# A change to a kernel

A Trainium2 kernel in raw Bass. Each change is traced through the code before it is run; then its result is given, and at the end why.

## The inputs

From the reference program:

~~~python
kernel_name = 'mk_conv_preact_d2_conv_nchw128_1a9ae1'
~~~

The reference program's inputs, by name, type and shape:

~~~text
x: float32 [16, 128, 64, 64]
L0_conv_g_pos: float32 [3, 128, 128, 3, 3]
L0_conv_g_neg: float32 [3, 128, 128, 3, 3]
L0_conv_bias: float32 [128]
L0_conv_input_factor: float32 []
L0_conv_output_factor: float32 []
L1_conv_Wq: float32 [64, 128]
L1_conv_Wk: float32 [64, 128]
L1_conv_Wv: float32 [64, 128]
L1_conv_B: float32 [64, 64]
L1_conv_Wm: float32 [128, 64]
~~~

## The kernel

This version passes the check below. Parts that the changes do not touch are left out, as marked.

~~~python
from contextlib import ExitStack
import concourse.bass as bass
from concourse import mybir
ALU = mybir.AluOpType
ACT = mybir.ActivationFunctionType
F32 = mybir.dt.float32
F16 = mybir.dt.float16
I16 = mybir.dt.int16
P = 128
B, H, W = 16, 64, 64
NP = 3
IC = 64
GROUP = 4
EPS = 1e-5
ROWS = 16
NG = H // ROWS
PX = ROWS * W
# ... lines 18 to 29 left out
Z_ACT = (18, 25, 35, 41)
KV_DVE = (22, 33, 40, 46)
SUMS_DVE = (24, 35, 42, 49)
Z_POOL = (18, 25, 35, 42)
ADD_POOL = (35, 42, 49, 59)
TAIL = {"KV_PE": (20, 26, 32, 36), "SUMS_PE": (22, 28, 34, 38), "MIX_PE": (26, 32, 36, 39),
        "KV_ACT": (20, 26, 32, 36), "SUMS_ACT": (22, 28, 34, 43), "MIX_ACT": (26, 32, 36, 46), "Z_ACT": (18, 23, 29, 35),
        "KV_DVE": (21, 27, 33, 36), "SUMS_DVE": (23, 29, 35, 44), "Z_POOL": (18, 23, 29, 35), "ADD_POOL": (27, 33, 37, 48)}
X_STATS = (0, 2, 4, 6)
X_SPREAD = 9
X_GROUP = 14
X_MOMENTS = 15
COMBINE = (20, 0)
DOUBLE = (17, 35)
# ... lines 44 to 50 stand in the diff
LEVEL = (17, 19, 20, 24)
QUANTISE = (18, 20, 21, 25)
SQUARE = (19, 21, 24, 26)
CUBIC = (20, 22, 27, 33)
TRANSFORM = (26, 29, 3, 11)
HIGH = (30, 32, 6, 14)
LAST_ORDER = (("keys_values", 0), ("keys_values", 1), ("sums", 0), ("keys_values", 2), ("sums", 1),
              ("keys_values", 3), ("queries", 0), ("sums", 2), ("queries", 1), ("sums", 3), ("queries", 2),
              ("mix", 0), ("queries", 3), ("mix", 1), ("mix", 2), ("mix", 3))
LEVELS = 127.0
C = 0.6 / LEVELS
ALPHA = 0.1 * C * C
WSCALE = 64.0
STEP = 2.0 ** -8
# ... lines 65 to 69 left out
def conv_layers_kernel(nc, x, g_pos, g_neg, bias, in_factor, out_factor, Wq, Wk, Wv, Bm, Wm, out):
# ... lines 71 to 75 left out
    with ctx:
        def sb(name, shape, dt=F32):
            return ctx.enter_context(nc.sbuf_tensor(name, shape, dt))
        def sem(name):
            return ctx.enter_context(nc.semaphore(name))
        xr = [sb(f"xr{i}", [P, H * W]) for i in range(RING)]
        f = sb("f", [P, H + 2, W])
        T = sb("T", [P, 2, 3, H // 4, 2, W], F16)
        shared = sb("shared", [P, NP * 4 * 3 * P + 4 * 3 * P])
        y2 = [shared[:, k * PX:(k + 1) * PX] for k in range(2)]
        pieces = [shared[:, 4 * PX + k * HALF:4 * PX + (k + 1) * HALF] for k in range(4)]
        t32 = sb("t32", [P, 3, TILES, 2, W])
        WH = sb("WH", [P, NP, 3, PRODUCTS, P], F16)
        WL = sb("WL", [P, NP, 3, PRODUCTS, P], F16)
        q16 = [sb(f"q16{i}", [P, PX], I16) for i in range(2)]
        m2 = sb("m2", [P, 2, HALF])
        duo = sb("duo", [P, 3, HALF])
        duo_flat = duo[:, :, :].rearrange("p a n -> p (a n)")
        delta = duo_flat[:, 0:PX].rearrange("p (t k c) -> p t k c", k=4, c=W)
        ab = duo_flat[:, PX:PX + HALF].rearrange("p (t e c) -> p t e c", e=2, c=W)
        uall = sb("uall", [P, NP, HPX], I16)
        u = [uall[:, i, :] for i in range(NP)]
        junk = sb("junk", [P, PX], F16)
        zf = pieces[3]
        q32 = pieces[3]
        z32 = sb("z32", [P, PX])
        last_t = T[:, :, :, :, :, :].rearrange("p a b c d e -> p (a b c d e)")
        last_f = f[:, :, :].rearrange("p r w -> p (r w)").bitcast(F16)
        def work(name, dt, size):
            first = sb(name, [P, size], dt) if dt == F16 else pieces[("ek", "ekv", "rec").index(name)]
            half_words = size * (2 if dt == F32 else 1)
            out = [first[:, :] if dt == F16 else first]
            src, at = (last_f, free_f) if name == "rec" else (last_t, free_t)
            for k in range(1, NG):
                piece = src[:, at[0]:at[0] + half_words]
                out.append(piece.bitcast(F32) if dt == F32 else piece)
                at[0] += half_words
            return out
        free_t, free_f = [0], [0]
        zh = work("zh", F16, PX)
        zl = work("zl", F16, PX)
        ek = work("ek", F32, HALF)
        ekv = work("ekv", F32, HALF)
        rec = work("rec", F32, HALF)
        def two(name, shape):
# ... lines 121 to 126 stand in the diff
        hst = sb("hst", [P, NG, 6])
        hmv = sb("hmv", [P, 2])
        hch = sb("hch", [P, 1])
        gin = two("gin", [P, GROUP + 1])
        gst = two("gst", [P, 6])
        gmv = two("gmv", [P, 2])
        gv = two("gv", [P, 1])
        rs = two("rs", [P, 1])
        sc1 = sb("sc1", [P, 1])
        bi1 = sb("bi1", [P, 1])
        bi2 = sb("bi2", [P, 1])
        wqkv = [sb(f"wqkv{i}", [P, 3 * IC], F16) for i in range(2)]
        eb2 = sb("eb2", [P, P])
        wmf = sb("wmf", [P, P])
        ident = sb("ident", [P, P])
        gsum = sb("gsum", [P, P])
        mask = sb("mask", [P, GROUP])
        mask_made = sem("mask_made")
        mhalf = sb("mhalf", [P, 1])
        bcol = sb("bcol", [P, 1])
        inf = sb("inf", [P, 1])
        outf = sb("outf", [P, 1])
        fin = sb("fin", [P, 1])
# ... lines 150 to 154 left out
        eye4 = sb("eye4", [P, P])
        wqk_in, wv_in, bm_in, wm_in = (xr[3][:, NP * CK + n * P:NP * CK + (n + 1) * P] for n in range(4))
        A = [ctx.enter_context(nc.psum_tensor(f"A{i}", [P, 2, HALF], F32)) for i in range(2)]
        low_pair = ctx.enter_context(nc.psum_tensor("B", [P, 2, HALF], F32))
# ... lines 159 to 202 left out
        biased = sem("biased")
        first_done = sem("first_done")
        tail_part = sem("tail_part")
        tail_stats = sem("tail_stats")
        tail_moments = sem("tail_moments")
        leveled = sem("leveled")
        quantised = sem("quantised")
        squared = sem("squared")
        f_ready = sem("f_ready")
        delta_made = sem("delta_made")
        ab_made = sem("ab_made")
        t_ready = sem("t_ready")
        th_ready = sem("th_ready")
        tl_ready = sem("tl_ready")
# ... lines 217 to 222 stand in the diff
        grouped = [sem("grouped0"), sem("grouped1")]
        gstats = [sem("gstats0"), sem("gstats1")]
        gmean = [sem("gmean0"), sem("gmean1")]
        gvar = [sem("gvar0"), sem("gvar1")]
        pool_step = [sem("pool_step0"), sem("pool_step1")]
        scale_made = sem("scale_made")
        scale_ready = sem("scale_ready")
        z_scale = sem("z_scale")
        zf_ready = sem("zf_ready")
        z_made = sem("z_made")
        zl_ready = sem("zl_ready")
        zh_ready = sem("zh_ready")
        last_zf = sem("last_zf")
        last_zl = sem("last_zl")
# ... lines 237 to 253 left out
        def waits_apart(eng, *waits):
            values = [v if isinstance(v, int) else eng.to_reg(v) for _, v in waits]
            eng.wait_ge(consts_made, 1)
            for (s, _), v in zip(waits, values):
                eng.wait_ge(s, v)
# ... lines 259 to 270 left out
        def nth(image, per_image, m, back=0):
            return image * per_image + (m + 1 - back * per_image)
# ... lines 273 to 275 left out
        def second(name, p, slot, images):
            prev2, prev = images[:2]
            last = B - 1 if isinstance(p, int) and p >= B - 1 else None
            if prev2:
                table = TAIL if last and p - 2 == B - 2 else STEADY
# ... lines 281 to 283 left out
            if prev and (images[2] or not last):
                table = TAIL if last and p - 1 == B - 2 else STEADY
# ... lines 286 to 289 left out
        def phases(eng, phase):
# ... lines 291 to 294 left out
            with eng.Fori(2 + RING, B - 5, RING) as p:
                for k in range(RING):
                    phase(p + k, (2 + k) % RING, (True, True, True, True))
            phase(B - 2, (B - 2) % RING, (True, True, True, True))
            phase(B - 1, (B - 1) % RING, (True, True, True, False))
            phase(B, B % RING, (True, True, False, False))
        @block.sync
        def _(sp):
# ... lines 303 to 306 left out
            def store(image, m, k):
                if isinstance(image, int) and image == B - 1:
# ... lines 309 to 334 left out
            for g in range(NG):
                sp.wait_ge(stats_in[0], g + 1)
                load(1, 1, g)
            def phase(p, m, images):
                prev2, prev, cur, nxt = images
# ... lines 340 to 342 left out
                if isinstance(p, int) and p == 0:
                    sp.wait_ge(w_turned, 9)
                    sp.wait_ge(sums_made, NP)
                if isinstance(p, int) and p == 1:
                    sp.wait_ge(w_diff, NP)
                    sp.wait_ge(small_turned, 1)
                if nxt and not (isinstance(p, int) and p + 2 >= B):
                    for g in range(NG):
                        sp.wait_ge(stats_in[0], nth(p + 1, NG, g))
# ... lines 352 to 354 left out
                if prev and cur:
# ... lines 356 to 360 left out
            for k in range(NG):
                sp.wait_ge(stored[k], 16 * B)
        @block.tensor
        def _(pe):
# ... lines 365 to 384 left out
            def taps(bank, plane, parity, h, j, fresh):
                pair, e = PLACE[j]
                tiles = slice(2 * h * TILES, 2 * (h + 1) * TILES)
                out = bank.rearrange("p (t w) -> p t w", w=W)
                for y, lo, hi in ((1, 0, W), (0, 1, W), (2, 0, W - 1)):
# ... lines 390 to 396 left out
            def others_read(p, slots, images):
                prev2, prev, cur, nxt = images
                for slot in slots:
                    if slot == X_GROUP and nxt:
                        pe.wait_ge(gvar[0], nth(p + 1, 1, 0))
                    if slot == X1_GROUP and prev:
# ... lines 403 to 412 left out
            def middle(p, parity, n, j, images):
                prev2, prev, cur, nxt = images
                h, i = divmod(n, NP)
                if j == 2:
# ... lines 417 to 419 left out
                    if not prev and h == 0:
                        pe.wait_ge(w_done, 3 * (i + 1))
                    if prev or n:
# ... lines 423 to 425 left out
                    elif prev:
                        earlier = (not (isinstance(p, int) and p <= 2), prev2, True, True)
                        others_read(p - 1, range(SLOTS - 6, SLOTS), earlier)
                if j == 1 and (prev or n >= 2):
# ... lines 430 to 443 left out
            def group_stats(which, image):
                pe.wait_ge(spread[which], nth(image, 1, 0))
                nc.tensor.matmul(low_pair[:, which, 0:GROUP + 1], gsum[:, :], gin[which][:, :],
# ... lines 447 to 459 left out
            def keys_values(image, k, w):
                pe.wait_ge(zh_ready, nth(image, NG, k))
                if isinstance(image, int) and image == 0 and k == 0:
                    pe.wait_ge(small_done, 1)
                if w:
                    pe.wait_ge(rounded, STEPS * B)
                project(banks[w][0], 1, w, (0, 1))
                project(banks[w][1], 2, w, (0, 1))
                if isinstance(image, int) and image == B - 1 and k % 2 == 0:
                    pe.wait_ge(last_zl, k // 2 + 1)
                elif isinstance(image, int) and image == B - 1:
# ... lines 471 to 475 left out
            def numerator_denominator(image, k, w):
                waits_apart(pe, (ekv_ready, nth(image, NG, k)))
# ... lines 478 to 525 left out
            def phase(p, m, images):
                prev2, prev, cur, nxt = images
                for slot in range(SLOTS):
# ... lines 529 to 531 left out
                    if place >= 4 and n == 0 and prev and cur:
# ... lines 533 to 538 left out
                    if not prev and slot in (2, 3, 4, 8, 9, 10):
                        turn_weights(1 + slot // 6, place - 2)
                    if not prev and slot == 13:
                        turn_small()
                    if slot == X_GROUP and nxt:
# ... lines 544 to 546 left out
                    if slot == X1_GROUP and prev:
# ... lines 548 to 571 left out
        def _(act):
# ... lines 573 to 577 left out
            def small_weights():
                act.wait_ge(small_turned, 1)
                nc.scalar.activation(wqkv[0][:, :], L[0][:, 0:3 * IC], ACT.Identity, scale=WSCALE)
                nc.scalar.activation(wmf[:, :], L[1][:, P:2 * P], ACT.Identity, scale=WSCALE).then_inc(small_high, 1)
# ... lines 582 to 585 left out
            def level(image, m, q):
# ... lines 587 to 589 left out
                if not (isinstance(image, int) and image == 0 and q < 2):
                    act.wait_ge(f_ready, nth(image, NG, q - 2))
                nc.scalar.activation(q16[b][:, :], xr[m][:, q * PX:(q + 1) * PX], ACT.Identity,
                                     bias=bi1[:, :], scale=sc1[:, :]).then_inc(leveled, 1)
            def cubic(image, q):
                b = q % 2
                act.wait_ge(quantised, nth(image, NG, q))
                if not (isinstance(image, int) and image == 0):
                    act.wait_ge(t_ready, nth(image, NG, min(q + 1, NG - 1), 1))
                nc.scalar.activation(f_rows(q), integers(q), ACT.Square, scale=ROOT
                                     ).then_inc(squared, 1)
            def rows_high(image, parity, g):
                act.wait_ge(t_ready, nth(image, NG, g))
                if not (isinstance(image, int) and image == 0):
# ... lines 604 to 607 left out
            def head_stats_x(q):
                act.wait_ge(loaded[q], 16)
                if q == 0:
                    nc.scalar.activation(shift[0][:, :], xr[0][:, 0:1], ACT.Identity, scale=-1.0).then_inc(shifted[0], 1)
                    act.wait_ge(shifted[0], 1)
                else:
                    act.wait_ge(stats_in[0], q)
                for k, func in enumerate((ACT.Identity, ACT.Square)):
                    if k:
                        act.wait_ge(passed[0], q + 2)
                    nc.scalar.activation(junk[:, :], xr[0][:, q * PX:(q + 1) * PX], func, bias=shift[0][:, :],
                                         accum_out=moments[0][:, k, q:q + 1]
                                         ).then_inc(stats_in[0] if k else passed[0], 2)
            def first_scaled():
                d = tap_weights(0)
                act.wait_ge(w_diff, 1)
                for k in range(2):
                    nc.scalar.activation(parts[:, k], d[:, 1 + k], ACT.Identity, scale=-CSCALE / 6
                                         ).then_inc(first_parts, 1)
            def channel_stats(which, src, image, q, before):
                if q == 0:
                    if not (isinstance(image, int) and image == 0):
                        act.wait_ge(spread[which], nth(image, 1, 0, 1))
                    nc.scalar.activation(shift[which][:, :], src[:, 0:1], ACT.Identity, scale=-1.0
                                         ).then_inc(shifted[which], 1)
                    act.wait_ge(shifted[which], nth(image, 1, 0))
                if before:
                    act.wait_ge(stats_in[before[0]], nth(before[1], NG, before[2]))
                for k, func in enumerate((ACT.Identity, ACT.Square)):
                    if k:
                        act.wait_ge(passed[which], nth(image, NG, q))
                    nc.scalar.activation(junk[:, :], src[:, q * PX:(q + 1) * PX], func, bias=shift[which][:, :],
                                         accum_out=moments[which][:, k, q:q + 1]
                                         ).then_inc(stats_in[which] if k else passed[which], 1)
# ... lines 642 to 647 left out
            def last_stats(m):
                act.wait_ge(tail_part, 3)
                act.wait_ge(stats_in[1], nth(B - 1, NG, 1))
                for k, func in enumerate((ACT.Identity, ACT.Square)):
                    if k:
                        act.wait_ge(passed[1], nth(B - 1, NG, 3))
                    nc.scalar.activation(junk[:, :], xr[m][:, 2 * PX:3 * PX], func, bias=shift[1][:, :],
                                         accum_out=moments[1][:, k, 2:3]).then_inc(stats_in[1] if k else passed[1], 2)
# ... lines 656 to 660 left out
            def adc_round(p, n, first):
# ... lines 662 to 665 left out
                nc.scalar.copy(u[i].rearrange("p (t k c) -> p k t c", k=4, c=W)[:, 0:4:3],
                               A[n % 2][:, :, :].rearrange("p e (t w) -> p e t w", w=W)).then_inc(rounded, 1)
            def double(p, h):
                act.wait_ge(rounded, nth(p, STEPS, NP * h))
                act.wait_ge(inner_made, nth(p, STEPS, NP * h))
                nc.scalar.activation(u[0], u[0], ACT.Identity, scale=2.0).then_inc(doubled, 1)
            def add_bias(p, m, h):
                xh = xr[m][:, h * HPX:(h + 1) * HPX]
                nc.scalar.activation(xh, xh, ACT.Identity, bias=bcol[:, :]).then_inc(biased, 1)
            def z_high(image, m, k, w):
                if k == 0:
                    act.wait_ge(z_scale, nth(image, 1, 0))
                nc.scalar.activation(zh[w], xr[m][:, k * PX:(k + 1) * PX], ACT.Identity,
                                     bias=bi2[:, :], scale=rs[1][:, :]).then_inc(zh_ready, 1)
            def z_split(image, m, k):
                if k == 0:
                    act.wait_ge(z_scale, nth(image, 1, 0))
                if k or not (isinstance(image, int) and image == 0):
                    act.wait_ge(zl_ready, nth(image, 2 * NG, 2 * k - 1))
                nc.scalar.activation(z32[:, :], xr[m][:, k * PX:(k + 1) * PX], ACT.Identity,
                                     bias=bi2[:, :], scale=rs[1][:, :]).then_inc(z_made, 1)
                act.wait_ge(z_made, nth(image, NG, k))
                if k or not (isinstance(image, int) and image == 0):
                    act.wait_ge(q_ready, nth(image, NG, k - 1))
                nc.scalar.copy(zh[0], z32[:, :]).then_inc(zh_ready, 1)
            def exponent(image, k, w):
                act.wait_ge(kv_ready, nth(image, NG, k))
                nc.scalar.activation(ek[w], banks[w][0], ACT.Exp, scale=1.0 / WSCALE).then_inc(exp_ready, 1)
            def guess(image, k, w):
# ... lines 695 to 697 left out
                nc.scalar.activation(rec[w], ek[w], ACT.Exp, scale=-1.0).then_inc(guess_ready, 1)
# ... lines 699 to 701 left out
            def evict(image, k):
                act.wait_ge(mix_ready, nth(image, NG, k))
                if k >= 2 or not (isinstance(image, int) and image == 0):
                    act.wait_ge(y_added[k % 2], nth(image, 32, 16 * (k // 2) - 1))
                nc.scalar.activation(y2[k % 2].rearrange("p (r c n) -> p c r n", r=2, n=QUART),
                                     low_pair[:, :, :].rearrange("p c (r n) -> p c r n", r=2), ACT.Identity,
                                     scale=1.0 / WSCALE).then_inc(evicted, 1)
# ... lines 709 to 722 left out
            def phase(p, m, images):
                prev2, prev, cur, nxt = images
                first = not prev
                before, two_before, after = (m + 3) % RING, (m + 2) % RING, (m + 1) % RING
                for slot in range(SLOTS):
# ... lines 728 to 732 left out
                    if place == 0 and n < 2 and prev and cur:
# ... lines 734 to 745 left out
                    if nxt and slot in X_STATS:
                        q = X_STATS.index(slot)
                        stats_x(p + 1, after, q, (0, p + 1, q - 1) if q else (1, p - 1, 1) if prev else (0, p, 3))
                    if not cur and slot == X1_STATS[2]:
                        last_stats(before)
                    if prev and cur and slot in X1_STATS[2:]:
                        q = X1_STATS.index(slot)
                        stats_x1(p - 1, before, q,
                                 (1, p - 1, 2) if q == 3 else (0, p + 1, 3) if nxt else (1, p - 1, 1))
                    if cur and slot in X1_STATS[:2]:
                        q = X1_STATS.index(slot)
                        stats_x1(p, m, q, (1, p, 0) if q else (1, p - 1, 3) if prev else (0, p + 1, 3))
# ... lines 758 to 763 left out
                    if nxt and slot in LEVEL:
                        level(p + 1, after, LEVEL.index(slot))
                    if nxt and slot in SQUARE:
                        cubic(p + 1, SQUARE.index(slot))
                    if nxt and slot in HIGH[:2]:
                        rows_high(p + 1, 1 - m % 2, HIGH.index(slot))
                if not cur and prev:
                    z_high(p - 1, before, 0, 0)
                    z_high(p - 1, before, 1, 1)
                    for k in range(NG):
                        exponent(p - 1, k, k)
                        if k < NG - 2:
                            z_high(p - 1, before, k + 2, k + 2)
                        if k:
                            guess(p - 1, k - 1, k - 1)
                    guess(p - 1, NG - 1, NG - 1)
            nc.scalar.preload_act_table_set("natural_log_exp_and_others")
# ... lines 781 to 786 stand in the diff
            level(0, 0, 0)
            level(0, 0, 1)
            cubic(0, 0)
            cubic(0, 1)
            level(0, 0, 2)
            cubic(0, 2)
            high_weights(0)
            rows_high(0, 0, 0)
            rows_high(0, 0, 1)
            phases(act, phase)
        @block.vector
        def _(dve):
            def weight_sums(i):
                d = tap_weights(i)
# ... lines 801 to 811 left out
                stt(out=left, in0=d[:, 0], scalar=-CSCALE / 6, in1=right, op0=ALU.mult, op1=ALU.add
                    ).then_inc(parts_made, 1)
                stt(out=far, in0=d[:, 0], scalar=CSCALE / 24, in1=right, op0=ALU.mult, op1=ALU.subtract
                    ).then_inc(parts_made, 1)
                dve.wait_ge(parts_made, made + 3)
                nc.vector.tensor_tensor(U[:, i, 0], left, half, ALU.add)
                nc.vector.tensor_tensor(U[:, i, 1], left, half, ALU.subtract)
# ... lines 819 to 821 left out
                stt(out=U[:, i, 2], in0=half, scalar=-0.5, in1=far, op0=ALU.mult, op1=ALU.add)
                stt(out=U[:, i, 3], in0=half, scalar=0.5, in1=far, op0=ALU.mult, op1=ALU.add
                    ).then_inc(sums_made, 1)
            def low_weights(i, y):
                n = 3 * i + y
                dve.wait_ge(w_high, n + 1)
                nc.vector.scalar_tensor_tensor(out=WL[:, i, y, :, :].rearrange("p j o -> p (j o)"),
                                               in0=turned(n), scalar=1.0,
                                               in1=WH[:, i, y, :, :].rearrange("p j o -> p (j o)"),
                                               op0=ALU.mult, op1=ALU.subtract).then_inc(w_done, 1)
            def small_low():
# ... lines 833 to 835 left out
                nc.vector.scalar_tensor_tensor(out=wqkv[1][:, :], in0=L[0][:, 0:3 * IC], scalar=WSCALE,
                                               in1=wqkv[0][:, :], op0=ALU.mult, op1=ALU.subtract
                                               ).then_inc(small_done, 1)
            def head_sums():
                count = 2.0 * PX
                nc.vector.memset(moments[0][:, :, 3], 0.0).then_inc(head_moments, 1)
                for i, q in enumerate((1, 3)):
                    dve.wait_ge(loaded[q], 16)
                    for h in range(2):
                        at = q * PX + h * HALF
                        nc.vector.bn_stats(hst[:, 2 * i + h, :], xr[0][:, at:at + HALF]).then_inc(head_stats, 1)
                dve.wait_ge(head_stats, NG)
                nc.vector.bn_aggr(hmv[:, :], hst[:, :, :].rearrange("p a b -> p (a b)")).then_inc(head_stats, 1)
                dve.wait_ge(head_stats, NG + 1)
                dve.wait_ge(shifted[0], 1)
                nc.vector.tensor_scalar(hch[:, :], hmv[:, 0:1], shift[0][:, :], None, ALU.add).then_inc(head_stats, 1)
                dve.wait_ge(head_stats, NG + 2)
                nc.vector.tensor_scalar(moments[0][:, 0, 1:2], hch[:, :], count, None, ALU.mult).then_inc(head_moments, 1)
                nc.vector.scalar_tensor_tensor(out=hmv[:, 0:1], in0=hch[:, :], scalar=hch[:, :], in1=hmv[:, 1:2],
                                               op0=ALU.mult, op1=ALU.add).then_inc(head_stats, 1)
# ... lines 856 to 879 stand in the diff
                nc.vector.bn_stats(gst[which][:, :], sums[:, 0:GROUP]).then_inc(gstats[which], 1)
                waits_apart(dve, (gstats[which], nth(image, 1, 0)))
                nc.vector.bn_aggr(gmv[which][:, :], gst[which][:, :]).then_inc(gmean[which], 1)
                dve.wait_ge(gmean[which], nth(image, 1, 0))
                nc.vector.tensor_scalar(gv[which][:, :], sums[:, GROUP:GROUP + 1], -1.0 / (GROUP * H * W),
                                        gmv[which][:, 1:2], ALU.mult, ALU.add).then_inc(gvar[which], 1)
            def quantise(image, q):
                dve.wait_ge(leveled, nth(image, NG, q))
                nc.vector.tensor_scalar(integers(q), q16[q % 2][:, :], LEVELS, -LEVELS, ALU.min, ALU.max
                                        ).then_inc(quantised, 1)
            def cubic_f(image, q):
                dve.wait_ge(squared, nth(image, NG, q))
                nc.vector.scalar_tensor_tensor(out=f_rows(q), in0=f_rows(q), scalar=KAPPA, in1=integers(q),
                                               op0=ALU.add, op1=ALU.mult).then_inc(f_ready, 1)
            def mixed(p, slot):
# ... lines 895 to 897 left out
                return () if isinstance(p, int) and p == 0 else (p - 1, STEPS - 1)
            def transform(image, g, mixed):
                dve.wait_ge(f_ready, nth(image, NG, min(g + 1, NG - 1)))
                if not (isinstance(image, int) and image == 0 and g == 0):
# ... lines 902 to 906 left out
                flat = duo_flat[:, 0:PX].rearrange("p (k w) -> p k w", w=W)
                nc.vector.tensor_tensor(flat, f[:, at + 2:at + 2 + ROWS, :], f[:, at:at + ROWS, :], ALU.subtract
                                        ).then_inc(delta_made, 1)
                mid = f[:, at + 1:at + 1 + ROWS, :].rearrange("p (t r) w -> p t (r w)", r=4)
                nc.vector.scalar_tensor_tensor(out=ab.rearrange("p t e w -> p t (e w)"),
                                               in0=mid[:, :, 0:2 * W], scalar=-4.0, in1=mid[:, :, 2 * W:4 * W],
                                               op0=ALU.mult, op1=ALU.add).then_inc(ab_made, 1)
                dve.wait_ge(delta_made, nth(image, NG, g))
                nc.vector.scalar_tensor_tensor(out=t32[:, 0].rearrange("p t e w -> p t (e w)"),
                                               in0=delta[:, :, 0:2].rearrange("p t e w -> p t (e w)"), scalar=-4.0,
                                               in1=delta[:, :, 2:4].rearrange("p t e w -> p t (e w)"),
                                               op0=ALU.mult, op1=ALU.add)
                for e, c in ((0, 2.0), (1, -2.0)):
                    nc.vector.scalar_tensor_tensor(out=t32[:, 1, :, e, :], in0=delta[:, :, 1], scalar=c,
                                                   in1=delta[:, :, 2], op0=ALU.mult, op1=ALU.add)
                dve.wait_ge(ab_made, nth(image, NG, g))
                nc.vector.tensor_tensor(t32[:, 2, :, 0, :], ab[:, :, 1, :], ab[:, :, 0, :], ALU.add)
                nc.vector.tensor_tensor(t32[:, 2, :, 1, :], ab[:, :, 1, :], ab[:, :, 0, :], ALU.subtract
                                        ).then_inc(t_ready, 1)
            def head_rows_low(g):
                for pair in range(3):
# ... lines 928 to 930 left out
                    last = nc.vector.tensor_tensor(low, t32[:, pair, :, :, :].rearrange("p t e w -> p (t e w)"),
                                                   high, ALU.subtract)
                last.then_inc(tl_ready, 1)
            def mix_middle(p, n, images):
                prev2, prev, cur, nxt = images
                h, i = divmod(n, NP)
                bank = A[n % 2]
                rows = u[i].rearrange("p (t k c) -> p t k c", k=4, c=W)
                minus, plus = duo[:, 0, :], duo[:, 1, :]
                def tiles(t):
                    return t.rearrange("p (t w) -> p t w", w=W)
# ... lines 942 to 945 left out
                elif prev:
                    dve.wait_ge(mid_mixed, nth(p - 1, STEPS, STEPS - 1))
                for g, slot in enumerate(TRANSFORM):
                    if n * 6 - 2 < slot <= n * 6 + 4 and (nxt or g > 1):
                        dve.wait_ge(t_ready, nth(p if g > 1 else p + 1, NG, g))
                if not n and (not prev or TRANSFORM[1] > 28):
                    dve.wait_ge(t_ready, nth(p, NG, 1))
                if i == 0 and (prev or h):
                    dve.wait_ge(summed, nth(p, HALVES, h - 1))
                if i == 1 and (prev or h):
                    dve.wait_ge(first_done, nth(p, HALVES, h - 1))
                near, far = bank[:, 0, :], bank[:, 1, :]
                nc.vector.tensor_tensor(minus, near, m2[:, 0, :], ALU.subtract)
                nc.vector.tensor_tensor(plus, far, m2[:, 1, :], ALU.add).then_inc(plus_made, 1)
                dve.wait_ge(plus_made, nth(p, STEPS, n))
                nc.vector.tensor_tensor(near, near, m2[:, 0, :], ALU.add)
                nc.vector.tensor_tensor(far, far, m2[:, 1, :], ALU.subtract).then_inc(minus_made, 1)
                dve.wait_ge(minus_made, nth(p, STEPS, n))
                nc.vector.scalar_tensor_tensor(out=rows[:, :, 2], in0=tiles(plus), scalar=4.0, in1=tiles(near),
                                               op0=ALU.mult, op1=ALU.add)
                nc.vector.scalar_tensor_tensor(out=rows[:, :, 1], in0=tiles(far), scalar=2.0, in1=tiles(minus),
                                               op0=ALU.mult, op1=ALU.add).then_inc(inner_made, 1)
                dve.wait_ge(inner_made, nth(p, STEPS, n))
                nc.vector.tensor_tensor(near, near, plus, ALU.add)
                nc.vector.scalar_tensor_tensor(out=far, in0=far, scalar=8.0, in1=minus, op0=ALU.mult, op1=ALU.add
                                               ).then_inc(mid_mixed, 1)
            def combine_planes(p, h):
# ... lines 973 to 978 left out
                nc.vector.tensor_tensor(u[1], u[0], u[1], ALU.add).then_inc(summed, 1)
            def first_residual(p, m, h):
# ... lines 981 to 986 left out
                nc.vector.tensor_tensor(u[1], u[1], u[2], ALU.add).then_inc(combined, 1)
                dve.wait_ge(combined, nth(p, HALVES, h))
                dve.wait_ge(biased, nth(p, HALVES, h))
                nc.vector.scalar_tensor_tensor(out=xh, in0=u[1], scalar=fin[:, :], in1=xh, op0=ALU.mult, op1=ALU.add
                                               ).then_inc(first_done, 1)
            def last_residual(m):
                p, h = B - 1, 1
# ... lines 994 to 997 left out
                for c in range(2):
# ... lines 999 to 1001 left out
                                            ).then_inc(clipped_last if c else tail_part, 1)
                    if c:
                        dve.wait_ge(clipped_last, nth(p, HALVES, h))
                    else:
                        dve.wait_ge(tail_part, 1)
                    nc.vector.tensor_tensor(u[1][:, cols], u[1][:, cols], u[2][:, cols], ALU.add
                                            ).then_inc(combined if c else tail_part, 1)
                    if c:
                        dve.wait_ge(combined, nth(p, HALVES, h))
                    else:
                        dve.wait_ge(tail_part, 2)
                    nc.vector.scalar_tensor_tensor(out=xh, in0=u[1][:, cols], scalar=fin[:, :], in1=xh,
                                                   op0=ALU.mult, op1=ALU.add).then_inc(first_done if c else tail_part, 1)
            def last_sums(m):
                count = 1.0 * PX
                dve.wait_ge(first_done, HALVES * B)
                for h in range(2):
                    at = 3 * PX + h * HALF
                    nc.vector.bn_stats(hst[:, h, :], xr[m][:, at:at + HALF]).then_inc(tail_stats, 1)
                dve.wait_ge(tail_stats, 2)
                nc.vector.bn_aggr(hmv[:, :], hst[:, 0:2, :].rearrange("p a b -> p (a b)")).then_inc(tail_stats, 1)
                dve.wait_ge(tail_stats, 3)
                nc.vector.tensor_scalar(hch[:, :], hmv[:, 0:1], shift[1][:, :], None, ALU.add).then_inc(tail_stats, 1)
                dve.wait_ge(tail_stats, 4)
                nc.vector.tensor_scalar(moments[1][:, 0, 3:4], hch[:, :], count, None, ALU.mult).then_inc(tail_moments, 1)
                nc.vector.scalar_tensor_tensor(out=hmv[:, 0:1], in0=hch[:, :], scalar=hch[:, :], in1=hmv[:, 1:2],
                                               op0=ALU.mult, op1=ALU.add).then_inc(tail_stats, 1)
                dve.wait_ge(tail_stats, 5)
                nc.vector.tensor_scalar(moments[1][:, 1, 3:4], hmv[:, 0:1], count, None, ALU.mult).then_inc(tail_moments, 1)
                dve.wait_ge(tail_moments, 2)
            def weighted_values(image, k, w):
                dve.wait_ge(exp_ready, nth(image, NG, k))
                nc.vector.scalar_tensor_tensor(out=ekv[w], in0=banks[w][1], scalar=1.0 / WSCALE, in1=ek[w],
                                               op0=ALU.mult, op1=ALU.mult).then_inc(ekv_ready, 1)
            def ratio(image, k, w):
# ... lines 1037 to 1041 left out
                nc.vector.scalar_tensor_tensor(out=by_half(rec[w]), in0=sums[w][0], scalar=2.0, in1=by_half(rec[w]),
                                               op0=ALU.subtract, op1=ALU.mult).then_inc(refined, 1)
# ... lines 1044 to 1047 left out
            def last_ratio_of(k):
                image = B - 1
# ... lines 1050 to 1052 left out
                nc.vector.scalar_tensor_tensor(out=by_half(rec[k]), in0=sums[k][0], scalar=2.0, in1=by_half(rec[k]),
                                               op0=ALU.subtract, op1=ALU.mult).then_inc(refined, 1)
                dve.wait_ge(refined, nth(image, NG, k))
                nc.vector.tensor_tensor(by_half(rec[k]), sums[k][1], by_half(rec[k]), ALU.mult).then_inc(last_ratio, 1)
            def last_gate(k):
                dve.wait_ge(q_ready, nth(B - 1, NG, k))
# ... lines 1059 to 1061 left out
            def second_residual(image, m, k, w):
                dve.wait_ge(mix_ready, nth(image, NG, k))
                for h in range(2):
                    xh = xr[m][:, k * PX:(k + 1) * PX].rearrange("p (r c n) -> p c r n", r=2, n=QUART)[:, h]
                    last = nc.vector.scalar_tensor_tensor(out=xh, in0=by_half(banks[w][h]), scalar=1.0 / WSCALE,
                                                          in1=xh, op0=ALU.mult, op1=ALU.add)
                last.then_inc(second_done, 1)
            def last_z_low(image, m, k):
# ... lines 1070 to 1072 left out
                nc.vector.tensor_scalar(z32, xr[m][:, k * PX:(k + 1) * PX], rs[1][:, :], bi2[:, :],
                                        ALU.mult, ALU.add).then_inc(last_zf, 1)
                dve.wait_ge(last_zf, k // 2 + 1)
                dve.wait_ge(zh_ready, nth(image, NG, k))
                nc.vector.tensor_tensor(zl[k], z32, zh[k], ALU.subtract).then_inc(last_zl, 1)
# ... lines 1078 to 1084 left out
            def phase(p, m, images):
                prev2, prev, cur, nxt = images
                first = not prev
                before, two_before = (m + 3) % RING, (m + 2) % RING
                for slot in range(SLOTS):
# ... lines 1090 to 1096 left out
                    second_layer(p, m, slot, images)
                    if cur and place == 4:
                        mix_middle(p, n, images)
                    if first and slot == 5:
                        weight_sums(2)
                    if first and slot == 15:
                        small_low()
                    if prev and slot == COMBINE[1]:
                        combine_planes(p - 1, 1)
                    if cur and slot in TRANSFORM[2:]:
                        g = TRANSFORM.index(slot)
                        transform(p, g, mixed(p, slot))
                    if prev and cur and slot == RESIDUAL[1]:
                        first_residual(p - 1, before, 1)
# ... lines 1111 to 1122 stand in the diff
                        combine_planes(p, 0)
                    if cur and slot == RESIDUAL[0]:
                        first_residual(p, m, 0)
                    if nxt and slot in QUANTISE:
                        quantise(p + 1, QUANTISE.index(slot))
                    if nxt and slot in CUBIC:
                        cubic_f(p + 1, CUBIC.index(slot))
                    if nxt and slot in TRANSFORM[:2]:
                        transform(p + 1, TRANSFORM.index(slot), mixed(p, slot))
                if not cur:
                    last_z_low(p - 1, before, 0)
                    weighted_values(p - 1, 0, 0)
                    last_z_low(p - 1, before, 2)
                    weighted_values(p - 1, 1, 1)
                    for k in range(NG):
                        last_ratio_of(k)
                        if k < NG - 2:
                            weighted_values(p - 1, k + 2, k + 2)
                        if k:
                            last_gate(k - 1)
                    last_gate(NG - 1)
                    for k in range(NG):
                        second_residual(p - 1, before, k, k)
            nc.vector.memset(bm_in, 0.0).then_inc(zeroed, 1)
            nc.vector.memset(eb2[:, :], 0.0).then_inc(zeroed, 1)
            for r in (0, H + 1):
                nc.vector.memset(f[:, r, :], 0.0).then_inc(pads_zero, 1)
            dve.wait_ge(const_step, 2)
# ... lines 1151 to 1157 stand in the diff
            cubic_f(0, 0)
            cubic_f(0, 1)
            dve.wait_ge(pads_zero, 2)
            quantise(0, 2)
            transform(0, 0, ())
            cubic_f(0, 2)
            for y in range(3):
                low_weights(0, y)
            transform(0, 1, ())
            head_rows_low(1)
            weight_sums(1)
            phases(dve, phase)
        @block.gpsimd
        def _(pool):
# ... lines 1172 to 1177 left out
            pool.wait_ge(c, 2)
            nc.gpsimd.tensor_scalar(eye4[:, :], ident[:, :], CSCALE, None, ALU.mult).then_inc(c, 1)
            gs = gsum[:, :].rearrange("p (b j) -> p b j", j=GROUP)
            pool.wait_ge(c, 4)
            nc.gpsimd.affine_select(out=gs, in_=gs, compare_op=ALU.is_ge, fill=0.0, base=0,
                                    pattern=[[-GROUP, P // GROUP], [0, GROUP]], channel_multiplier=1).then_inc(c, 1)
            pool.wait_ge(c, 5)
            nc.gpsimd.affine_select(out=gs, in_=gs, compare_op=ALU.is_ge, fill=0.0, base=GROUP - 1,
                                    pattern=[[GROUP, P // GROUP], [0, GROUP]], channel_multiplier=-1).then_inc(c, 1)
            pool.wait_ge(c, 6)
            nc.gpsimd.memset(mhalf[:, :], -0.5).then_inc(consts_made, 1)
            pool.wait_ge(consts_made, 1)
            pool.wait_ge(mask_made, 1)
            def weight_difference(i):
# ... lines 1192 to 1197 stand in the diff
                nc.gpsimd.tensor_scalar(rs[which][:, :], gv[which][:, :], EPS, None, ALU.add).then_inc(s, 1)
                pool.wait_ge(s, nth(image, 2, 0))
                nc.gpsimd.tensor_tensor(rs[which][:, :], rs[which][:, :], mhalf[:, :], ALU.pow).then_inc(s, 1)
            def scale_x(image):
                inverse_std(0, image)
                pool.wait_ge(pool_step[0], nth(image, 2, 1))
                if not (isinstance(image, int) and image == 0):
                    pool.wait_ge(leveled, nth(image, NG, NG - 1, 1))
                else:
                    pool.wait_ge(factor_scaled, 1)
                nc.gpsimd.tensor_tensor(sc1[:, :], rs[0][:, :], inf[:, :], ALU.mult).then_inc(scale_made, 1)
                waits_apart(pool, (scale_made, nth(image, 1, 0)))
                nc.gpsimd.tensor_scalar(bi1[:, :], gmv[0][:, 0:1], sc1[:, :], -1.0, ALU.mult, ALU.mult
                                        ).then_inc(scale_ready, 1)
            def scale_z(image):
                inverse_std(1, image)
                waits_apart(pool, (pool_step[1], nth(image, 2, 1)))
                nc.gpsimd.tensor_scalar(bi2[:, :], gmv[1][:, 0:1], rs[1][:, :], -1.0, ALU.mult, ALU.mult
                                        ).then_inc(z_scale, 1)
            def z_rest(image, k):
                for h in range(2):
                    cols = slice(h * HALF, (h + 1) * HALF)
                    waits_apart(pool, (zh_ready, nth(image, NG, k)))
                    nc.gpsimd.tensor_tensor(zl[0][:, cols], z32[:, cols], zh[0][:, cols], ALU.subtract
                                            ).then_inc(zl_ready, 1)
            def z_low(image, m, k, w):
                for h in range(2):
                    c = 2 * k + h
                    done = 2 * (k // 2) + h
                    if done == 0:
                        waits_apart(pool, (z_scale, nth(image, 1, 0)))
                    else:
                        waits_apart(pool, (zl_ready, nth(image, 2 * NG, done - 1)))
                    nc.gpsimd.tensor_scalar(zf, xr[m][:, c * HALF:(c + 1) * HALF], rs[1][:, :],
                                            bi2[:, :], ALU.mult, ALU.add).then_inc(zf_ready, 1)
# ... lines 1233 to 1235 left out
                    nc.gpsimd.tensor_tensor(zl[w][:, cols], zf, zh[w][:, cols], ALU.subtract
                                            ).then_inc(zl_ready, 1)
            def rows_low(image, parity, g):
                for pair in range(3):
                    waits_apart(pool, (th_ready, nth(image, NP * NG, NP * g + pair)))
                    high, low = (T[:, part, pair, g * TILES:(g + 1) * TILES, :, :]
                                 .rearrange("p t e w -> p (t e w)") for part in range(2))
                    last = nc.gpsimd.tensor_tensor(low, t32[:, pair, :, :, :].rearrange("p t e w -> p (t e w)"),
                                                   high, ALU.subtract)
                last.then_inc(tl_ready, 1)
            def add_mix(image, m, k):
                waits_apart(pool, (evicted, nth(image, NG, k)))
                nc.gpsimd.dma_start(xr[m][:, k * PX:(k + 1) * PX], y2[k % 2], accum_op=ALU.add
                                    ).then_inc(y_added[k % 2], 16)
            def second_layer(p, m, slot, images):
                at = second("Z_POOL", p, slot, images)
                if at:
                    z_rest(at[0], at[2])
                at = second("ADD_POOL", p, slot, images)
                if at:
                    add_mix(at[0], (m + at[1]) % RING, at[2])
            def phase(p, m, images):
                prev2, prev, cur, nxt = images
# ... lines 1259 to 1264 stand in the diff
                        rows_low(p + 1, 1 - m % 2, LOW.index(slot))
                    if nxt and slot == X_MOMENTS:
                        scale_x(p + 1)
                    if prev and slot == X1_MOMENTS:
                        scale_z(p - 1)
                if not cur:
                    for k in (1, 3):
                        z_low(p - 1, before, k, k)
            weight_difference(0)
            scale_x(0)
            weight_difference(1)
            rows_low(0, 0, 0)
            pool.wait_ge(sums_made, 2)
# ... lines 1278 to 1281 left out
_OUT = ((B, P, H, W), "float32")
# ... lines 1283 to 1298 left out
~~~

## The check

Each version is built for the chip and then run in the instruction-level simulator with its race detector on. The run must end, and the outputs must be finite and agree with the reference within bounds. A version can fail by a data race, a semaphore race, a deadlock, NaN or inf, wrong values, a read of memory that it has not written, or a refusal by the build. The simulator fills memory that was never written with NaN and refuses most reads of bytes that still belong to an earlier tile. The race detector takes semaphore waits and drains, with what follows from them, as order. Queue order serves between TensorE's matmuls and transposes, except in the row-tile case below; on another engine it does not order a compute instruction's write after an earlier compute instruction's read, whatever the distance. It also counts as data races, when nothing orders them, two engines on one PSUM bank and 32-partition quadrant, reads included; two matmuls from different row tiles of one tiling mode into one bank and quadrant; and two Pool instructions in which different Q7 cores both read or both write the same 16 partitions, the cores being counted from each operand's start partition. A wait on an engine's compute instruction covers its earlier compute instructions. Most reads of SBUF or PSUM bytes last written under another tensor's name are refused, padding included.

## Change 1, to the kernel above

~~~diff
--- before.py
+++ after.py
@@ -44,7 +44,7 @@
 RESIDUAL = (23, 8)
 BIAS = (17, 32)
 X1_STATS = (26, 31, 8, 9)
-X1_SPREAD = 12
+X1_SPREAD = 11
 X1_GROUP = 15
 LOW = (28, 33, 8, 11)
 X1_MOMENTS = 15
@@ -121,6 +121,7 @@
             return [sb(f"{name}{i}", shape) for i in range(2)]
         shift = two("shift", [P, 1])
         moments = [sb(f"moments{i}", [P, 2, NG]) for i in range(2)]
+        pairs = [sb(f"pairs{i}", [P, 2, NG // 2]) for i in range(2)]
         total = two("total", [P, 2])
         mean = two("mean", [P, 1])
         chan = two("chan", [P, 1])
@@ -217,6 +218,7 @@
         stats_in = [sem("stats_in0"), sem("stats_in1")]
         shifted = [sem("shifted0"), sem("shifted1")]
         passed = [sem("passed0"), sem("passed1")]
+        paired = [sem("paired0"), sem("paired1")]
         totalled = [sem("totalled0"), sem("totalled1")]
         averaged = [sem("averaged0"), sem("averaged1")]
         spread = [sem("spread0"), sem("spread1")]
@@ -781,6 +783,10 @@
             act.wait_ge(consts_made, 1)
             head_stats_x(0)
             head_stats_x(2)
+            act.wait_ge(mask_made, 1)
+            act.wait_ge(averaged[0], 2)
+            nc.scalar.activation(gin[0][:, 0:GROUP], mask[:, :], ACT.Identity, scale=chan[0][:, :]
+                                 ).then_inc(spread[0], 1)
             act.wait_ge(factors_loaded, 16 * 3)
             nc.scalar.activation(inf[:, :], inf[:, :], ACT.Identity, scale=LEVELS).then_inc(factor_scaled, 1)
             first_scaled()
@@ -856,24 +862,22 @@
                 dve.wait_ge(head_stats, NG + 3)
                 nc.vector.tensor_scalar(moments[0][:, 1, 1:2], hmv[:, 0:1], count, None, ALU.mult).then_inc(head_moments, 1)
                 dve.wait_ge(head_moments, 3)
-            def spread_stats(which, image):
+            def spread_head():
                 N = float(H * W)
-                dve.wait_ge(stats_in[which], nth(image, NG, NG - 1))
-                dve.wait_ge(passed[which], nth(image, NG, NG - 1))
-                nc.vector.tensor_reduce(total[which][:, :], moments[which][:, :, :], mybir.AxisListType.X, ALU.add
-                                        ).then_inc(totalled[which], 1)
-                dve.wait_ge(totalled[which], nth(image, 1, 0))
-                nc.vector.tensor_scalar(mean[which][:, :], total[which][:, 0:1], 1.0 / N, None, ALU.mult
-                                        ).then_inc(averaged[which], 1)
-                dve.wait_ge(averaged[which], nth(image, 2, 0))
-                nc.vector.scalar_tensor_tensor(out=gin[which][:, GROUP:GROUP + 1], in0=total[which][:, 0:1],
-                                               scalar=mean[which][:, :], in1=total[which][:, 1:2],
+                dve.wait_ge(stats_in[0], NG)
+                dve.wait_ge(passed[0], NG)
+                nc.vector.memset(pairs[0][:, :, :], 0.0).then_inc(paired[0], 1)
+                nc.vector.tensor_reduce(total[0][:, :], moments[0][:, :, :], mybir.AxisListType.X, ALU.add
+                                        ).then_inc(totalled[0], 1)
+                dve.wait_ge(totalled[0], 1)
+                nc.vector.tensor_scalar(mean[0][:, :], total[0][:, 0:1], 1.0 / N, None, ALU.mult
+                                        ).then_inc(averaged[0], 1)
+                dve.wait_ge(averaged[0], 1)
+                nc.vector.scalar_tensor_tensor(out=gin[0][:, GROUP:GROUP + 1], in0=total[0][:, 0:1],
+                                               scalar=mean[0][:, :], in1=total[0][:, 1:2],
                                                op0=ALU.mult, op1=ALU.subtract)
-                nc.vector.tensor_scalar(chan[which][:, :], mean[which][:, :], shift[which][:, :], None, ALU.subtract
-                                        ).then_inc(averaged[which], 1)
-                dve.wait_ge(averaged[which], nth(image, 2, 1))
-                nc.vector.tensor_scalar(gin[which][:, 0:GROUP], mask[:, :], chan[which][:, :], None, ALU.mult
-                                        ).then_inc(spread[which], 1)
+                nc.vector.tensor_scalar(chan[0][:, :], mean[0][:, :], shift[0][:, :], None, ALU.subtract
+                                        ).then_inc(averaged[0], 1)
             def group_moments(which, image):
                 sums = low_pair[:, which, :]
                 dve.wait_ge(grouped[which], nth(image, 1, 0))
@@ -1111,12 +1115,8 @@
                     if not cur and slot == 3:
                         last_residual(before)
                         last_sums(before)
-                    if nxt and slot == X_SPREAD:
-                        spread_stats(0, p + 1)
                     if nxt and slot == X_MOMENTS:
                         group_moments(0, p + 1)
-                    if prev and slot == X1_SPREAD:
-                        spread_stats(1, p - 1)
                     if prev and slot == X1_MOMENTS:
                         group_moments(1, p - 1)
                     if cur and slot == COMBINE[0]:
@@ -1151,7 +1151,7 @@
             nc.vector.tensor_reduce(mask[:, :], ident[:, :].rearrange("p (b j) -> p j b", j=GROUP),
                                     mybir.AxisListType.X, ALU.add).then_inc(mask_made, 1)
             head_sums()
-            spread_stats(0, 0)
+            spread_head()
             group_moments(0, 0)
             weight_sums(0)
             quantise(0, 1)
@@ -1192,6 +1192,25 @@
                 pool.wait_ge(g_loaded[i], 32)
                 gi = gp[:, i * CK:(i + 1) * CK]
                 nc.gpsimd.tensor_tensor(gi, gi, gn[:, i * CK:(i + 1) * CK], ALU.subtract).then_inc(w_diff, 1)
+            def spread_stats(which, image):
+                N = float(H * W)
+                waits_apart(pool, (stats_in[which], nth(image, NG, NG - 1)), (passed[which], nth(image, NG, NG - 1)))
+                nc.gpsimd.tensor_tensor(pairs[which][:, :, :], moments[which][:, :, 0:2], moments[which][:, :, 2:4],
+                                        ALU.add).then_inc(paired[which], 1)
+                waits_apart(pool, (paired[which], nth(image, 1, 0)))
+                nc.gpsimd.tensor_tensor(total[which][:, :], pairs[which][:, :, 0], pairs[which][:, :, 1], ALU.add
+                                        ).then_inc(totalled[which], 1)
+                waits_apart(pool, (totalled[which], nth(image, 1, 0)))
+                nc.gpsimd.tensor_scalar(mean[which][:, :], total[which][:, 0:1], 1.0 / N, None, ALU.mult
+                                        ).then_inc(averaged[which], 1)
+                waits_apart(pool, (averaged[which], nth(image, 2, 0)))
+                nc.gpsimd.tensor_scalar(chan[which][:, :], mean[which][:, :], shift[which][:, :], None, ALU.subtract
+                                        ).then_inc(averaged[which], 1)
+                nc.gpsimd.tensor_scalar(gin[which][:, GROUP:GROUP + 1], total[which][:, 0:1], mean[which][:, :],
+                                        total[which][:, 1:2], ALU.mult, ALU.subtract)
+                waits_apart(pool, (averaged[which], nth(image, 2, 1)))
+                nc.gpsimd.tensor_scalar(gin[which][:, 0:GROUP], mask[:, :], chan[which][:, :], None, ALU.mult
+                                        ).then_inc(spread[which], 1)
             def inverse_std(which, image):
                 s = pool_step[which]
                 waits_apart(pool, (gvar[which], nth(image, 1, 0)))
@@ -1259,6 +1278,10 @@
                 before, two_before = (m + 3) % RING, (m + 2) % RING
                 for slot in range(SLOTS):
                     second_layer(p, m, slot, images)
+                    if nxt and slot == X_SPREAD:
+                        spread_stats(0, p + 1)
+                    if prev and slot == X1_SPREAD:
+                        spread_stats(1, p - 1)
                     if cur and slot in LOW[2:]:
                         rows_low(p, m % 2, LOW.index(slot))
                     if nxt and slot in LOW[:2]:
~~~

### Trace

1. The hunks in order.
 - `X1_SPREAD` goes from 12 to 11.
 - New buffers `pairs0/1`, [P, 2, 2] fp32.
 - New semaphores `paired0/1`.
 - ACT prologue: waits on `mask_made` and `averaged[0]`, then an activation writes `gin[0][:, 0:GROUP]` and increments `spread[0]`.
 - DVE: `spread_stats` becomes `spread_head`, for image 0 only. It adds a memset of `pairs[0]` and leaves the masked product to ACT.
 - DVE phase: both `spread_stats` calls are removed.
 - DVE prologue: calls `spread_head()`.
 - Pool: a new `spread_stats` with two pairwise adds, mean, chan and both parts of `gin`.
 - Pool phase: calls it at `X_SPREAD` (9) and `X1_SPREAD` (11).

2. Space. `pairs` adds two buffers of 16 bytes per partition before padding, so growth is small. All operands of the new Pool instructions (`moments`, `pairs`, `total`, `mean`, `chan`, `shift`, `mask`, `gin`) are SBUF tensors, so the rule in the Trainium skill's PSUM page that GpSimd cannot reach PSUM is not touched. Shapes: `moments[:, :, 0:2]` plus `[:, :, 2:4]` gives [P, 2, 2], and the halves of `pairs` give [P, 2]. These agree.

3. Semaphore counts. `paired[0]` gets 1 from the DVE memset. For image 1 Pool raises it to 2 and waits `nth(1, 1, 0)` = 2. `paired[1]` starts on Pool: image 0 gives 1 and the wait is 1. `averaged[0]` is 2 after the head; image 1 waits 3 and 4, each after one increment. For image 15, `averaged[1]` waits 31 and 32. Are increments of `paired[0]` from DVE and Pool ordered? Pool's `scale_x(0)` waits `gvar[0]` >= 1, which DVE issues after the memset, so the Pool increment for image 1 follows it. The counts match.

4. Does the head hang? `head_stats_x(0)` and `(2)` each add 2 to `stats_in[0]` and `passed[0]`, giving 4. `spread_head` waits 4 on each and raises `averaged[0]` to 2. ACT waits exactly 2, and increments `spread[0]` to 1. PE can then group and DVE's `group_moments(0, 0)` proceeds. ACT needs nothing from a later DVE step at that point, so no cycle forms.

5. Is `gin[0][:, GROUP]` covered for PE in the head? DVE writes it before the second `averaged[0]` increment, and ACT's wait for 2 covers it. PE waits on `spread[0]`, after that ACT instruction. That closes transitively. `mask` is covered by `mask_made` on ACT, and on Pool by `pool.wait_ge(mask_made, 1)`.

6. Pool's own ordering in a middle trip, image 5, which 0. `pairs` is read after `paired[0]` >= 6, `total` after `totalled[0]` >= 6, `mean` after `averaged[0]` >= 11, and `chan` after >= 12. The product for `gin[:, GROUP]` carries no increment, but the following masked product increments `spread[0]`, and a wait on that covers it. Rewrites for image 6 come after `scale_x(5)` waited `gvar[0]` >= 6, which follows `grouped` and thus PE's read and the Pool reads. The GPSIMD page's warning about cores reading other cores' partitions does not apply either, since every operand starts at partition 0.

7. ACT overwrites `moments` and `shift` for a next image after `spread[which]` reaches the previous count. For image 1, which 0, that count came from ACT itself, but ACT had waited `averaged[0]` >= 2, behind the DVE reads of `moments[0]` and `shift[0]`. This is ordered.

8. The removed DVE code took waits on `stats_in` and `passed` with it. In a steady trip DVE still waits `grouped[which]`, which PE reaches through `spread`, hence through Pool's waits on ACT. DVE's write of `moments[1]` column 3 in `last_sums` at phase 16 follows `group_moments(1, 14)` in phase 15, so it is ordered after Pool's read for image 14.

9. Now the last image, phase p = 16, with `cur` false. Which columns of `moments[1]` does each engine write? ACT at slot 8 runs `last_stats`, writing column 2 with `then_inc(..., 2)` on `passed[1]` and `stats_in[1]`. The earlier columns leave 62, so both reach 64. DVE at slot 3 runs `last_sums`, writing `moments[1][:, 0, 3:4]` and `moments[1][:, 1, 3:4]`, each `.then_inc(tail_moments, 1)`. Column 3 therefore never raises `stats_in[1]` or `passed[1]`.

10. What did the old reader rely on? `last_sums` ends with `dve.wait_ge(tail_moments, 2)`, and the old `spread_stats(1, 15)` followed on the same DVE queue. The new reader is Pool at slot 11, waiting only `stats_in[1]` >= 64 and `passed[1]` >= 64, then reading `moments[1][:, :, 2:4]`, which holds column 3.

11. Could ACT's increments carry the order instead? `last_stats` waits `tail_part` 3 and `stats_in[1]` 62. The third `tail_part` increment is DVE's c = 0 residual, before the c = 1 part, before `first_done` and before `last_sums`. It therefore says nothing about column 3. ACT's 64 can arrive while DVE still runs `bn_stats`.

12. Could another Pool wait before slot 11 cover it? With six steps of six slots, 36 slots, `ADD_POOL` in `TAIL` gives 37 (slot 1) and 48 (slot 12). The slot 1 wait is on `evicted`, for mix work at slot 0, whose DVE inputs precede `last_sums`. Slot 12 is too late. `Z_POOL` ends at 35, in phase 15. On ACT, `SUMS_ACT` 43 lands at slot 7, while DVE's matching `SUMS_DVE` 44 lands at slot 8; `MIX_ACT` 46 comes at slot 10, after `last_stats`. The bodies of some of these lines are left out, but no printed wait of Pool or ACT names `tail_moments`. Nothing orders the read.

13. Remaining places. Pool at slot 11 of a steady phase needs ACT's slot 8 and 9 statistics, which depend on no later Pool work in the printed lines; no deadlock shows. The head memset of `pairs[0]` is harmless.

14. Weighing. The head and steady state close. The tail leaves Pool's first pairwise add for image 15 reading `moments[1]` column 3 with no wait that follows DVE's two writes. The race detector should report this whatever the timing; wrong values would be a secondary effect if the read really comes early. The forecast is a data race.

Verdict before the run: it fails with a data race (chance of passing: 4 in 100).

### Result

The version failed with a data race.

~~~text
RaceCondition: Single-core race (core 0)
WRITE(moments1) without proper synchronization with prior op READ(moments1) which is Pool instruction #673, but this WRITE is only synchronized with Pool instructions through #671.
Prior Instruction I-14750 :  PL TensorTensor wait:S[passed1]>=64 out=[dt.float32@pairs1_set:[[4, 128], [1, 4]]] in=[dt.float32@moments1_set:[[8, 128], [4, 2], [1, 2]], dt.float32@moments1_set+2:[[8, 128], [4, 2], [1, 2]]] op=AluOpType.add  update:S[paired1]++1
Current Instruction I-13006 : DVE TensorScalarPtr wait:S[tail_stats]>=4 out=[dt.float32@moments1_set+3:[[8, 128], [1, 1]]] in=[dt.float32@hch_set:[[1, 128], [1, 1]], 1024] op0=AluOpType.mult reverse0=False op1=AluOpType.bypass reverse1=False apply_transpose=False is_tensor_scalar_addr=False is_scalar_tensor_tensor=False is_tensor_tensor_scan=False negate_second_output=False  update:S[tail_moments]++1
~~~

## Trying a fix

Steps 9 to 12 found it: I-14750 is Pool's image-15 pairwise add behind passed1 >= 64, and I-13006 is the first write of moments1 column 3 in `last_sums`, which raises only tail_moments. Pool must wait for its 2, at `which` 1 and image B - 1 only.

~~~diff
--- before.py
+++ after.py
@@ -1196,4 +1196,6 @@
                 N = float(H * W)
                 waits_apart(pool, (stats_in[which], nth(image, NG, NG - 1)), (passed[which], nth(image, NG, NG - 1)))
+                if which and isinstance(image, int) and image == B - 1:
+                    pool.wait_ge(tail_moments, 2)
                 nc.gpsimd.tensor_tensor(pairs[which][:, :, :], moments[which][:, :, 0:2], moments[which][:, :, 2:4],
                                         ALU.add).then_inc(paired[which], 1)
~~~

A count of 2 covers both DVE writes of column 3, so Pool's add reads after them. `last_sums` runs at slot 3 of phase 16 and needs nothing printed from Pool at slot 11 or later, so no cycle shows. The test on `which` keeps phase 14, where image 15 has `which` 0, from hanging. What remains is a second fault behind the first, perhaps in left-out tail lines; the rest of the trace closes, so a pass is likely. Chance of passing: 88 in 100.

The patched version passed the check.

The run confirms that the wait for 2 on `tail_moments` closes the race and that no second fault or deadlock hid behind it; the patched version was not run on a chip. The patch cures the fault and keeps the whole change. The same wait could stand in Pool's phase, before `spread_stats(1, p - 1)` when `cur` is false.

## Why change 1 failed

Before the change, `dve.wait_ge(tail_moments, 2)` at the end of `last_sums` protected the reader, which followed on the same queue. The deciding rule comes from the code: a moved reader loses its old queue's waits. The Trainium skill's architecture page says engines run in parallel and synchronize only through semaphores. On a chip Pool could sum column 3 from image 14, giving wrong statistics for image 15 (not run).

The trace in hindsight. The deciding work is steps 9 to 11, and they hold. Step 12 rests partly on left-out bodies and on an inferred 36 slots; the result confirms that no hidden wait orders the pair. Step 14 left open whether the read really comes early; the message settles it for this simulation, since the Pool read is the prior instruction and the DVE write the current one. The absence of a head deadlock fits the message, which concerns image 15, and the pass of the patched version bears it out.

To carry over. When a reader moves from one engine to another, list every writer of its input, special last-trip writers included, and check that its new waits cover each of them, by the write's own increment, for a compute instruction's write by that of a later compute instruction on the writer's engine, or through a chain of waits; a wait left on the old queue does not travel with it.
